# A change to a kernel

A Trainium2 kernel in Tile for eight cores. Each change is traced through the code before it is run; then its result is given, and at the end why.

## The inputs

From the reference program:

~~~python
kernel_name = 'mk_conv_preact_d1_conv_nchw768_r2_e411df'
_drawn_inputs = setup_float32
def setup_float32(seed: int=0):
    np.random.seed(seed)
    _w = jnp.asarray
    def _rec_inputs():
        import jax
        import jax.numpy as jnp
        _gk = jax.random.key(0)
        x = -0.0002221 + 1 * jax.random.normal(jax.random.fold_in(_gk, 1), (32, 384, 32, 32), jnp.float32)
        return x
    x = _rec_inputs()
    def _L0_conv_setup():
        import jax, jax.numpy as jnp
        import numpy as np
        DIM = 384
        HEADS = 12
        B, C, H, W = (32, DIM, 32, 32)
        key = jax.random.key(0)
        k1, k2, k3, k4 = jax.random.split(key, 4)
        x = jax.random.normal(k1, (B, C, H, W), dtype=jnp.float32)
        scale = 1.0 / np.sqrt(DIM)
        qkv_w = jax.random.normal(k2, (DIM, DIM), dtype=jnp.float32) * scale
        temp = jnp.ones((HEADS, 1), dtype=jnp.float32)
        out_w = jax.random.normal(k3, (DIM, DIM), dtype=jnp.float32) * scale
        out_b = jax.random.normal(k4, (DIM,), dtype=jnp.float32) * 0.01
        return {'x': x, 'qkv_w': qkv_w, 'temp': temp, 'out_w': out_w, 'out_b': out_b}
    _L0_conv_all = _L0_conv_setup()
    _L0_conv_in = {k: v for k, v in _L0_conv_all.items() if k in ('qkv_w', 'temp', 'out_w', 'out_b')}
    del _L0_conv_all
    return {'x': x, 'L0_conv_qkv_w': _L0_conv_in['qkv_w'], 'L0_conv_temp': _L0_conv_in['temp'], 'L0_conv_out_w': _L0_conv_in['out_w'], 'L0_conv_out_b': _L0_conv_in['out_b']}
def setup_float32(seed=0):
    import zlib
    import numpy as np
    out = dict(_drawn_inputs(seed))
    spreads = {'L0_conv_temp': (1.0, 0.6)}
    factors = {'L0_conv_out_b': 6.263}
    for name, (base, spread) in spreads.items():
        noise = np.random.default_rng([zlib.crc32(name.encode()), seed]).standard_normal(out[name].shape)
        drawn = base * np.exp(spread * noise) if base else spread * noise
        out[name] = jnp.asarray(drawn.astype(out[name].dtype))
    for name, factor in factors.items():
        out[name] = (out[name] * factor).astype(out[name].dtype)
    return out
def setup_inputs():
    return {k: jnp.asarray(v).astype(jnp.bfloat16) for k, v in setup_float32(0).items()}
~~~

## The kernel

This version passes the check below.

~~~python
from contextlib import ExitStack
from concourse import mybir
from concourse.libnrt import PhysicalAddress, get_dma_mask_from_physical, logical_to_physical_core_id
BF = mybir.dt.bfloat16
F32 = mybir.dt.float32
I32 = mybir.dt.int32
ET = mybir.EngineType
ALU = mybir.AluOpType
ACTF = mybir.ActivationFunctionType
AX = mybir.AxisListType
NB = 4
NLAND = 2
NWARM = 11
NPRE = 2
PIECES = [[[(0, 1), (1, 3)], [(0, 2), (2, 3)]]] * 2 + [[[(0, 3)], [(0, 2), (2, 3)]]] * (NB - 3) + [[[(0, 3)], [(0, 3)]]]
SEM = {}
FREE = 0
def pieces(b, u, s):
    return [(0, 1), (1, 2), (2, 3)] if (b, u, s) == (0, 0, 0) else PIECES[b][u]
def sender(b, s, u, k0):
    return min(s, 1) if (u, k0) == (1, 2) else s
for _b in range(NB):
    for _s in range(7):
        for _u in range(2):
            for _k, _ in pieces(_b, _u, _s):
                if sender(_b, _s, _u, _k) < _s:
                    SEM[_b, _s, _u, _k] = SEM[_b, 1, _u, _k]
                elif (_b - NLAND, _s, _u, _k) in SEM:
                    SEM[_b, _s, _u, _k] = SEM[_b - NLAND, _s, _u, _k]
                else:
                    SEM[_b, _s, _u, _k] = FREE
                    FREE += 1
def input_shard_spec():
    return {"x": (("core_a", "core_b", "hbm"), None, None, None)}
def _route(src, dst, node):
    return PhysicalAddress.from_phys(dst, node_id=node), get_dma_mask_from_physical(src, dst)
def kernel(tc, ins, outs):
    nc = tc.nc
    V, A, T, P = nc.vector, nc.scalar, nc.tensor, nc.gpsimd
    out = outs[0]
    o4 = out.rearrange("b (p k) (u v) w -> b u p k (v w)", k=3, u=2)
    x = ins["x"].rearrange("b (p k) h w -> b p k (h w)", k=3)
    with ExitStack() as es:
        cp = es.enter_context(tc.sbuf_pool(name="const", bufs=1))
        sb = es.enter_context(tc.sbuf_pool(name="sb", bufs=2))
        s1 = es.enter_context(tc.sbuf_pool(name="s1", bufs=1))
        ps = es.enter_context(tc.psum_pool(name="ps", bufs=1))
        def big(tag="e"):
            return ps.tile([128, 512], F32, tag=tag, name=tag, bufs=3)
        def small(shape, dt):
            return ps.tile(shape, dt, tag="sm", name="sm", bufs=2)
        xt = [cp.tile([128, 3, 1024], BF, name=f"x{b}") for b in range(NB)]
        land = [[cp.tile([128, 2, 1536], BF, name=f"land{r}_{s}") for s in range(7)] for r in range(NLAND)]
        qn = cp.tile([128, 3, 384], BF, name="qn")
        on = cp.tile([128, 3, 384], BF, name="on")
        tb = cp.tile([128, 12], BF, name="tb")
        bb = cp.tile([128, 3], BF, name="bb")
        for k in range(3):
            for u in range(2):
                nc.sync.dma_start(out=xt[0][:, k, u * 512:u * 512 + 512], in_=x[0, :, k, u * 512:u * 512 + 512])
        nc.sync.dma_start(out=qn[:], in_=ins["L0_conv_qkv_w"].rearrange("(j p) c -> p j c", p=128))
        nc.sync.dma_start(out=on[:], in_=ins["L0_conv_out_w"].rearrange("(p k) c -> p k c", k=3))
        nc.sync.dma_start(out=tb[:], in_=ins["L0_conv_temp"].rearrange("h o -> (h o)").partition_broadcast(128))
        nc.sync.dma_start(out=bb[:], in_=ins["L0_conv_out_b"].rearrange("(p k) -> p k", k=3))
        for b in range(1, NB):
            nc.sync.dma_start(out=xt[b][:], in_=x[b])
        ident = cp.tile([128, 128], BF, name="ident")
        G = cp.tile([128, 128], F32, name="G")
        Gd = cp.tile([128, 128], F32, name="Gd")
        Ga = cp.tile([128, 128], F32, name="Ga")
        msk = cp.tile([128, 3, 12], F32, name="msk")
        msk2 = cp.tile([128, 2, 12], F32, name="msk2")
        E = cp.tile([128, 384], BF, name="E")
        ones = cp.tile([128, 128], BF, name="ones")
        wrm = cp.tile([128, 512], BF, name="wrm")
        eps5 = cp.tile([128, 2], F32, name="eps5")
        eps8 = cp.tile([128, 24], F32, name="eps8")
        zero = cp.tile([1, 128], BF, name="zero")
        mhalf = cp.tile([128, 1], F32, name="mhalf")
        scr = cp.tile([128, 1], F32, name="scr")
        piTs = [cp.tile([128, 1024], BF, name=f"piT{i}") for i in range(2)]
        V.memset(wrm[:].bitcast(F32), 0.5)
        V.memset(scr[:], 1.0)
        V.memset(eps5[:, 0:1], 0.0)
        V.memset(eps5[:, 1:2], 1e-5)
        V.memset(eps8[:], 1e-8)
        V.memset(mhalf[:], -0.5)
        V.memset(ones[:], 1.0)
        V.memset(zero[:], 0.0)
        for t in piTs:
            V.memset(t[:].bitcast(F32), 0.0)
        ND = 2176.0 / 3072.0
        def band(t, pattern, mult, width):
            P.affine_select(out=t, in_=t, compare_op=ALU.is_ge, fill=0.0, base=0, pattern=pattern, channel_multiplier=mult)
            P.affine_select(out=t, in_=t, compare_op=ALU.is_ge, fill=0.0, base=width - 1,
                            pattern=[[-s, n] for s, n in pattern], channel_multiplier=-mult)
        P.memset(ident[:], 1.0)
        band(ident[:], [[-1, 128]], 1, 1)
        P.memset(G[:], 0.25)
        band(G[:].rearrange("p (g f) -> p g f", f=4), [[-4, 32], [0, 4]], 1, 4)
        P.tensor_scalar(out=Gd[:], in0=G[:], scalar1=ND, scalar2=None, op0=ALU.mult)
        P.tensor_scalar(out=Ga[:], in0=G[:], scalar1=1.0 / 3072.0, scalar2=None, op0=ALU.mult)
        P.memset(msk[:], 1.0)
        band(msk[:], [[128, 3], [-32, 12]], 1, 32)
        def late_consts():
            P.memset(msk2[:], 1.0)
            band(msk2[:].rearrange("p a (j h) -> p (a j) h", h=4), [[0, 6], [-32, 4]], 1, 32)
            P.memset(E[:], 1.0)
            band(E[:], [[1, 384]], -32, 32)
        bias = cp.tile([128, 3], F32, name="bias")
        maskt = cp.tile([128, 3, 12], F32, name="maskt")
        w1T = cp.tile([128, 3, 384], BF, name="w1T")
        w2T = cp.tile([128, 3, 3, 128], BF, name="w2T")
        cc = es.enter_context(tc.collective(replica_groups=[list(range(8))],
                                            shared_outs=[t[:] for lr in land for t in lr],
                                            sems=FREE + NB - NLAND))
        def warm(n, rhs=None):
            if n:
                pd = big()
                for _ in range(n):
                    T.matmul(pd[:], lhsT=wrm[:, :128], rhs=wrm[:] if rhs is None else rhs, start=True, stop=True)
        def bn(b, st, pieces, lo, hi):
            for n in range(lo, hi):
                k, a, e = pieces[n]
                V.bn_stats(out=st[:, n], in_=xt[b][:, k, a:e])
        FULL = [(k, u * 512, u * 512 + 512) for k in range(3) for u in range(2)]
        PART = [(0, 0, 512), (1, 0, 512), (1, 512, 640), (2, 0, 512), (2, 512, 1024)]
        def fold(b, st, pg):
            mv = sb.tile([128, 2], F32, name="mv")
            nm = sb.tile([128, 1], F32, name="nm")
            ve = sb.tile([128, 1], F32, name="ve")
            rs = sb.tile([128, 1], F32, name="rs")
            mh = sb.tile([128, 2], BF, name="mh")
            gs = sb.tile([128, 2], F32, name="gs")
            wp = sb.tile([128, 3, 384], BF, name="wp")
            def aggr():
                V.bn_aggr(out=mv[:], in_=st[:, 0:6 if b else 5])
            def ex2():
                V.scalar_tensor_tensor(out=mv[:, 1:2], in0=mv[:, 0:1], scalar=mv[:, 0:1], in1=mv[:, 1:2],
                                       op0=ALU.mult, op1=ALU.add)
            def group():
                if b:
                    T.matmul(pg[:], lhsT=G[:], rhs=eps5[:], start=True, stop=False)
                T.matmul(pg[:], lhsT=(G if b else Gd)[:], rhs=mv[:], start=False, stop=True)
            def evac():
                V.tensor_scalar(out=nm[:], in0=pg[:, 0:1], scalar1=pg[:, 0:1], scalar2=-1.0, op0=ALU.mult, op1=ALU.mult)
            def msq():
                V.tensor_copy(gs[:], pg[:])
            def var():
                V.tensor_scalar(out=ve[:], in0=nm[:], scalar1=(gs if b == 1 else pg)[:, 1:2], scalar2=1e-5, op0=ALU.add, op1=ALU.max)
                P.tensor_tensor(out=rs[:], in0=ve[:], in1=mhalf[:], op=ALU.pow)
            def mhi():
                V.tensor_copy(mh[:, 0:1], gs[:, 0:1])
            def mlo():
                V.tensor_tensor(out=mh[:, 1:2], in0=gs[:, 0:1], in1=mh[:, 0:1], op=ALU.subtract)
            def scale():
                for k in range(3):
                    (P if b == 1 else V).tensor_scalar(out=wp[:, k], in0=w1T[:, k], scalar1=rs[:], scalar2=None, op0=ALU.mult)
            return (wp, mh), [aggr, ex2, group, evac, msq, var, mhi, mlo, scale]
        def stats0():
            xb = xt[0]
            pg = small([128, 2], F32)
            late_consts()
            st = sb.tile([128, 6, 6], F32, name="st")
            sa = sb.tile([128, 2, 2], F32, name="sa")
            ja = s1.tile([128, 512], BF, name="ja")
            for n, (k, a, e) in enumerate([(0, 512, 1024), (1, 640, 1024)]):
                A.activation(out=ja[:, :e - a], in_=xb[:, k, a:e], func=ACTF.Identity, accum_out=sa[:, n, 0:1])
                A.activation(out=ja[:, :e - a], in_=xb[:, k, a:e], func=ACTF.Square, accum_out=sa[:, n, 1:2])
            T.matmul(pg[:], lhsT=G[:], rhs=eps5[:], start=True, stop=False)
            for n in range(2):
                T.matmul(pg[:], lhsT=Ga[:], rhs=sa[:, n], start=False, stop=False)
            def w1tr(k):
                pt = big("em"[k % 2])[:].bitcast(BF)
                for j in range(3):
                    T.transpose(pt[:, j * 128:(j + 1) * 128], qn[:, j, k:384:3], ident[:])
                A.copy(w1T[:, k], pt[:, :384])
            w1tr(0)
            bn(0, st, PART, 0, 5)
            res, steps = fold(0, st, pg)
            for f in steps[:3]:
                f()
            w1tr(1)
            w1tr(2)
            for f in steps[3:7]:
                f()
            V.tensor_copy(bias[:], bb[:])
            V.tensor_copy(maskt[:, 0], tb[:])
            steps[7]()
            for j in (2, 1, 0):
                V.tensor_tensor(out=maskt[:, j], in0=msk[:, j], in1=maskt[:, 0], op=ALU.mult)
            steps[8]()
            for j in range(3):
                pt = big("em"[j % 2])[:].bitcast(BF)
                for k in range(3):
                    T.transpose(pt[:, k * 128:(k + 1) * 128], on[:, k, j * 128:(j + 1) * 128], ident[:])
                A.mul(w2T[:, j].rearrange("p k m -> p (k m)"), pt[:, :384], -1.0)
            warm(NPRE)
            return res
        def sample(b, wp, mh, fill, more):
            xb = xt[b]
            if more:
                st1 = sb.tile([128, 6, 6], F32, name="st")
            nbn = iter(range(6))
            def stat(n=1):
                for _ in range(n if more else 0):
                    i = next(nbn)
                    bn(b + 1, st1, FULL, i, i + 1)
            w = sb.tile([128, 3, 1024], BF, name="w")
            wq = sb.tile([128, 3, 1024], BF, name="wq")
            wqT = sb.tile([128, 3, 8, 128], BF, name="wqT")
            nrm = sb.tile([128, 3, 2], F32, name="nrm")
            inv = sb.tile([128, 3], F32, name="inv")
            Bm = sb.tile([128, 3, 12], BF, name="Bm")
            nb = sb.tile([128, 3], F32, name="nb")
            pws, pts = {}, {}
            half = [slice(0, 512), slice(512, 1024)]
            def mm(j, u, ks=(0, 1, 2)):
                if 0 in ks:
                    pws[j, u] = big("em"[u])
                pw = pws[j, u]
                for k in ks:
                    T.matmul(pw[:], lhsT=wp[:, k, j * 128:(j + 1) * 128], rhs=xb[:, k, half[u]], start=(k == 0), stop=(k == 2))
            def sq(j, u):
                A.activation(out=wq[:, j, half[u]], in_=pws[j, u][:], func=ACTF.Square, bias=nb[:, j:j + 1],
                             accum_out=nrm[:, j, u:u + 1])
            def cpw(j, u, eng):
                if eng is not A:
                    eng.tensor_scalar(out=w[:, j, half[u]], in0=pws[j, u][:], scalar1=nb[:, j:j + 1], scalar2=None, op0=ALU.add)
                else:
                    A.activation(out=w[:, j, half[u]], in_=pws[j, u][:], func=ACTF.Identity, bias=nb[:, j:j + 1])
            def nadd(js):
                V.tensor_tensor(out=inv[:, js], in0=nrm[:, js, 0], in1=nrm[:, js, 1], op=ALU.add)
            def nmax(js):
                V.tensor_scalar(out=inv[:, js], in0=inv[:, js], scalar1=1e-24, scalar2=None, op0=ALU.max)
            def nboth(j):
                V.tensor_scalar(out=inv[:, j:j + 1], in0=nrm[:, j, 0:1], scalar1=nrm[:, j, 1:2], scalar2=1e-24,
                                op0=ALU.add, op1=ALU.max)
            def nrec(js):
                V.reciprocal(inv[:, js], inv[:, js])
            def nmask(js):
                n = js.stop - js.start
                V.tensor_tensor(out=Bm[:, js], in0=maskt[:, js], in1=inv[:, js].unsqueeze(2).to_broadcast([128, n, 12]),
                                op=ALU.mult)
            def tr(j):
                pt = pts[j] = big("eme"[j])[:].bitcast(BF)
                for t in range(8):
                    T.transpose(pt[:, t * 128:(t + 1) * 128], wq[:, j, t * 128:(t + 1) * 128], ident[:])
            def trc(j, eng, lo=0, hi=1024):
                o = wqT[:, j].rearrange("p t m -> p (t m)")[:, lo:hi]
                if eng is A:
                    A.copy(o, pts[j][:, lo:hi])
                else:
                    V.tensor_copy(o, pts[j][:, lo:hi])
            mm(0, 0, (0, 1))
            pb = small([128, 3, 2], F32)
            for j in range(3):
                for k in range(3):
                    T.matmul(pb[:, j], lhsT=wp[:, k, j * 128:(j + 1) * 128], rhs=mh[:], start=(k == 0), stop=(k == 2))
            mm(0, 0, (2,))
            V.tensor_reduce(out=nb[:], in_=pb[:], axis=AX.X, op=ALU.add, negate=True)
            for j, u in ((0, 1), (1, 0), (1, 1), (2, 0), (2, 1)):
                mm(j, u)
            for j in range(3):
                for u in range(2):
                    sq(j, u)
            js01, js2 = slice(0, 2), slice(2, 3)
            pss = small([128, 8, 12], F32)
            res = steps = None
            def step(i):
                if more:
                    steps[i]()
            if b:
                stat(2)
                cpw(0, 0, V)
                stat()
                cpw(0, 1, V)
                cpw(1, 0, V)
            else:
                res, steps = fold(1, st1, small([128, 2], F32))
                stat(4)
                cpw(0, 0, V)
                stat()
            nadd(js01)
            nmax(js01)
            nrec(js01)
            nmask(js01)
            if b == 0:
                stat()
            nboth(2)
            if b == 0:
                step(0)
            nrec(js2)
            nmask(js2)
            tr(0)
            if b:
                cpw(1, 1, A)
            else:
                step(1)
                cpw(0, 1, A)
                cpw(1, 0, A)
            cpw(2, 0, A)
            T.matmul(pss[:].rearrange("p t h -> p (t h)"), lhsT=zero[:], rhs=zero[:, :96], start=True, stop=False)
            for j in range(3):
                for t in range(8):
                    T.matmul(pss[:, t], lhsT=wq[:, j, t * 128:(t + 1) * 128], rhs=Bm[:, j], start=False,
                             stop=(j == 2 and t == 7))
            tr(1)
            if b == 0:
                step(2)
            tr(2)
            if b:
                trc(0, V)
            if b == 1:
                warm(2)
            mx = sb.tile([128, 8], F32, name="mx")
            V.tensor_reduce(out=mx[:], in_=pss[:], axis=AX.X, op=ALU.max)
            sc = sb.tile([128, 8, 12], F32, name="sc")
            V.tensor_tensor(out=sc[:], in0=pss[:], in1=mx[:].unsqueeze(2).to_broadcast([128, 8, 12]), op=ALU.subtract)
            A.activation(out=sc[:], in_=sc[:], func=ACTF.Exp)
            if b:
                stat()
            trc(1, A)
            if b:
                trc(2, A)
            else:
                trc(2, A, 0, 512)
            fill(False)
            cpw(2, 1, A)
            if b == 0:
                cpw(1, 1, A)
            fill(True)
            pd = small([128, 2, 12], F32)
            T.matmul(pd[:].rearrange("p a h -> p (a h)"), lhsT=G[:], rhs=eps8[:], start=True, stop=False)
            se = sb.tile([128, 8], F32, name="se")
            V.tensor_reduce(out=se[:], in_=sc[:], axis=AX.X, op=ALU.add)
            if b == 0:
                step(3)
            V.reciprocal(se[:], se[:])
            if b == 0:
                step(4)
            pi = sb.tile([128, 8, 12], BF, name="pi")
            V.tensor_tensor(out=pi[:], in0=sc[:], in1=se[:].unsqueeze(2).to_broadcast([128, 8, 12]), op=ALU.mult)
            piT = piTs[b % 2]
            ptp = small([12, 1024], BF)
            for t in range(8):
                T.transpose(ptp[:, t * 128:(t + 1) * 128], pi[:, t], ident[:])
            if b:
                stat()
            else:
                step(5)
                trc(0, V)
                trc(2, V, 512, 1024)
            V.tensor_copy(piT[0:12, :512], ptp[:, :512])
            if b:
                A.copy(piT[0:12, 512:], ptp[:, 512:])
                stat()
            else:
                V.tensor_copy(piT[0:12, 512:], ptp[:, 512:])
            y = sb.tile([128, 3, 1024], BF, name="y")
            ot = sb.tile([128, 2, 3, 512], BF, name="ot")
            pps, pos, pbs = {}, {}, {}
            pooled = more
            def expand(u, j):
                pps[u, j] = big()
                T.matmul(pps[u, j][:], lhsT=E[:, j * 128:(j + 1) * 128], rhs=piT[:, half[u]], start=True, stop=True)
            def resid(u, k):
                pos[u, k] = big("m")
                if u == 0 or not pooled:
                    T.matmul(pos[u, k][:], lhsT=ident[:], rhs=xb[:, k, half[u]], start=True, stop=False)
            def pe(u, j):
                pbs[u, j] = sb.tile([128, 512], BF, tag="pb", name="pb", bufs=4)
                if b:
                    A.mul(pbs[u, j][:], pps[u, j][:], na[:, j:j + 1])
                else:
                    A.copy(pbs[u, j][:], pps[u, j][:])
            def ym(u, j):
                V.tensor_tensor(out=y[:, j, half[u]], in0=w[:, j, half[u]], in1=pbs[u, j][:], op=ALU.mult)
            def yd(u, j):
                V.scalar_tensor_tensor(out=y[:, j, half[u]], in0=pps[u, j][:], scalar=na[:, j:j + 1], in1=w[:, j, half[u]],
                                       op0=ALU.mult, op1=ALU.mult)
            def mm2(u, k, js):
                if u == 1:
                    resid(1, k)
                for j in js:
                    T.matmul(pos[u, k][:], lhsT=ow[:, j, k], rhs=y[:, j, half[u]],
                             start=(pooled and u == 1 and j == js[0]), stop=(j == js[-1]))
            def ev(u, k):
                if u == 1 and pooled:
                    tmp = sb.tile([128, 512], BF, tag="tmp", name="tmp", bufs=3)
                    A.activation(out=tmp[:], in_=pos[u, k][:], func=ACTF.Identity, bias=bias[:, k:k + 1])
                    P.tensor_tensor(out=ot[:, u, k], in0=tmp[:], in1=xb[:, k, half[u]], op=ALU.add)
                else:
                    A.activation(out=ot[:, u, k], in_=pos[u, k][:], func=ACTF.Identity, bias=bias[:, k:k + 1])
            for t in range(8):
                T.matmul(pd[:], lhsT=ones[:], rhs=pi[:, t].unsqueeze(1).to_broadcast([128, 2, 12]), start=False, stop=False)
            for j in (0, 1, 2) if b else (1, 0, 2):
                for t in range(8):
                    T.matmul(pd[:, 0, 4 * j:4 * j + 4], lhsT=wqT[:, j, t], rhs=pi[:, t, 4 * j:4 * j + 4],
                             start=False, stop=(j == 2 and t == 7))
            for j in range(3):
                expand(0, j)
            if b:
                for k in range(3):
                    resid(0, k)
            else:
                for j in range(3):
                    pe(0, j)
                for k in range(2):
                    resid(0, k)
                    expand(1, k)
            dm = sb.tile([128, 2, 3, 4], F32, name="dm")
            ds = sb.tile([128, 2, 3], F32, name="ds")
            na = sb.tile([128, 3], F32, name="na")
            if b and more:
                res, steps = fold(b + 1, st1, small([128, 2], F32))
            V.tensor_tensor(out=dm[:].rearrange("p a j h -> p a (j h)"), in0=pd[:], in1=msk2[:], op=ALU.mult)
            if b:
                step(0)
            V.tensor_reduce(out=ds[:], in_=dm[:], axis=AX.X, op=ALU.add)
            if b:
                step(1)
            V.reciprocal(na[:], ds[:, 0])
            V.tensor_tensor(out=na[:], in0=ds[:, 1], in1=na[:], op=ALU.mult)
            if b == 0:
                ow = s1.tile([128, 3, 3, 128], BF, name="ow")
                def fw(j, ks, eng):
                    if eng is A:
                        A.mul(ow[:, j, ks], w2T[:, j, ks], na[:, j:j + 1])
                    else:
                        V.tensor_scalar(out=ow[:, j, ks], in0=w2T[:, j, ks], scalar1=na[:, j:j + 1], scalar2=None, op0=ALU.mult)
                k0, k12 = slice(0, 1), slice(1, 3)
                js = (0, 1, 2)
                fw(0, k0, V)
                fw(1, k0, V)
                ym(0, 0)
                ym(0, 1)
                fw(2, k0, A)
                ym(0, 2)
                for j in js:
                    T.matmul(pos[0, 0][:], lhsT=ow[:, j, 0], rhs=y[:, j, half[0]], start=False, stop=(j == 2))
                expand(1, 2)
                fw(2, k12, A)
                fw(0, k12, V)
                fw(1, k12, V)
                pe(1, 0)
                V.tensor_tensor(out=y[:, 2, half[1]], in0=pps[1, 2][:], in1=w[:, 2, half[1]], op=ALU.mult)
                step(6)
                ev(0, 0)
                mm2(0, 1, js)
                pe(1, 1)
                ym(1, 0)
                step(7)
                ym(1, 1)
                step(8)
                ev(0, 1)
                resid(0, 2)
                mm2(0, 2, js)
                ev(0, 2)
            else:
                ow = w2T
                js = (1, 0, 2)
                yd(0, 1)
                for j in (0, 2):
                    pe(0, j)
                step(2)
                step(3)
                ym(0, 0)
                step(4)
                ym(0, 2)
                step(5)
                expand(1, 1)
                for n, j in enumerate(js):
                    T.matmul(pos[0, 0][:], lhsT=ow[:, j, 0], rhs=y[:, j, half[0]], start=False, stop=(j == js[-1]))
                    if n < 2:
                        expand(1, (0, 2)[n])
                pe(1, 0)
                pe(1, 2)
                ev(0, 0)
                yd(1, 1)
                step(6)
                ym(1, 0)
                step(7)
                ym(1, 2)
                step(8)
                for k in (1, 2):
                    mm2(0, k, js)
                    ev(0, k)
            exchange(b, ot, PIECES[b][:1])
            for k in range(2):
                mm2(1, k, js)
                ev(1, k)
            def rest(evac):
                if evac:
                    ev(1, 2)
                    exchange(b, ot, [[], PIECES[b][1][1:] if more else PIECES[b][1]])
                else:
                    mm2(1, 2, js)
            if more:
                exchange(b, ot, [[], PIECES[b][1][:1]])
            else:
                rest(False)
                rest(True)
            return ot, rest, res
        def exchange(b, ot, halves):
            lr = land[b % NLAND]
            parts = [(u, k0, k1) for u, hs in enumerate(halves) for k0, k1 in hs]
            for arm in tc.SwitchCoreId([ET.Pool, ET.SP]):
                me = arm.logical % 8
                six = range(1, 7)
                base = arm.logical - me
                def own(u, k0, k1):
                    nc.sync.dma_start(out=o4[b, u, :, k0:k1], in_=ot[:, u, k0:k1])
                def engines(s):
                    src = logical_to_physical_core_id(base + 1 + s, arm.node_id_4)
                    return bin(get_dma_mask_from_physical(src, arm.pa.phys)).count("1")
                def got(s, u, k0, k1):
                    piece = lr[s][:, u, k0 * 512:k1 * 512]
                    for p0, p1 in pieces(b, u, s):
                        senders = [r for r in range(7) if sender(b, r, u, p0) == s]
                        if senders and k0 <= p0 and p1 <= k1:
                            cc.wait_inc(cc.sems[SEM[b, s, u, p0]], sum(engines(r) for r in senders),
                                        acquire=[lr[r][:, u, p0 * 512:p1 * 512] for r in senders])
                    nc.sync.dma_start(out=o4[4 * (s + 1) + b, u, :, k0:k1],
                                      in_=piece.rearrange("p (k f) -> p k f", f=512))
                if me == 0:
                    if b == 0 and parts[0][0] == 0:
                        cc.wait_entry_barrier(synchronizes=[])
                        own(0, 0, 1)
                        got(0, 0, 0, 1)
                        own(0, 1, 2)
                        got(0, 0, 1, 2)
                        own(0, 2, 3)
                        got(0, 0, 2, 3)
                        for p in parts:
                            for s in six:
                                got(s, *p)
                    else:
                        for p in parts:
                            own(*p)
                        for p in parts:
                            got(0, *p)
                        for p in parts:
                            for s in six:
                                got(s, *p)
                        if parts[-1] == (1, 2, 3) and 0 < b <= NB - NLAND:
                            for s in range(7):
                                dst = logical_to_physical_core_id(base + 1 + s, arm.node_id_4)
                                pa, mask = _route(arm.pa.phys, dst, arm.node_id_4)
                                cc.remote_sem_update(cc.sems[FREE + b - 1], pid=pa.pnc, routing_id=pa.rid,
                                                     dma_engine_mask=mask & -mask, release=[land[(b - 1) % NLAND][s][:]])
                else:
                    dst = logical_to_physical_core_id(base, arm.node_id_4)
                    pa, mask = _route(arm.pa.phys, dst, arm.node_id_4)
                    if b >= NLAND and parts[0][0] == 0:
                        cc.wait_inc(cc.sems[FREE + b - NLAND], 1, acquire=[], block_collective=True)
                    for u, k0, k1 in [(u, *p) for u, a, e in parts for p in pieces(b, u, me - 1) if a <= p[0] and p[1] <= e]:
                        cc.remote_dma(lr[me - 1][:, u, k0 * 512:k1 * 512], ot[:, u, k0:k1].rearrange("p k f -> p (k f)"),
                                      remote_sem=cc.sems[SEM[b, me - 1, u, k0]], pid=pa.pnc,
                                      routing_id=pa.rid, dma_engine_mask=mask)
        with tc.manual_schedule(engines={ET.PE, ET.Activation, ET.DVE, ET.Pool}):
            A.activation(out=scr[:], in_=scr[:], func=ACTF.Exp)
            warm(NWARM)
            nxt = stats0()
            fill = lambda evac: None
            for b in range(NB):
                ot, rest, nxt = sample(b, *nxt, fill, b + 1 < NB)
                fill = rest or (lambda evac: None)
~~~

## The check

Each version is built for the chip and then run in the instruction-level simulator with its race detector on. The run must end, and the outputs must be finite and agree with the reference within bounds. A version can fail by a data race, a semaphore race, a deadlock, NaN or inf, wrong values, a read of memory that it has not written, or a refusal by the build. The simulator fills memory that was never written with NaN and refuses most reads of bytes that still belong to an earlier tile. Tile gives a tile its slot at its first write; tiles of one tag take their slots in the order in which the code first writes them, while other ready work may be reordered; a deadlock over slots is found when the kernel is built. The race detector takes semaphore waits and drains, with what follows from them, as order. Queue order serves between TensorE's matmuls and transposes, except in the row-tile case below; on another engine it does not order a compute instruction's write after an earlier compute instruction's read, whatever the distance. It also counts as data races, when nothing orders them, two engines on one PSUM bank and 32-partition quadrant, reads included; two matmuls from different row tiles of one tiling mode into one bank and quadrant; and two Pool instructions in which different Q7 cores both read or both write the same 16 partitions, the cores being counted from each operand's start partition. A wait on an engine's compute instruction covers its earlier compute instructions. Most reads of SBUF or PSUM bytes last written under another tensor's name are refused, padding included.

## Change 1, to the kernel above

~~~diff
--- before.py
+++ after.py
@@ -12,11 +12,14 @@
 NLAND = 2
 NWARM = 11
 NPRE = 2
-PIECES = [[[(0, 1), (1, 3)], [(0, 2), (2, 3)]]] * 2 + [[[(0, 3)], [(0, 2), (2, 3)]]] * (NB - 3) + [[[(0, 3)], [(0, 3)]]]
 SEM = {}
 FREE = 0
 def pieces(b, u, s):
-    return [(0, 1), (1, 2), (2, 3)] if (b, u, s) == (0, 0, 0) else PIECES[b][u]
+    if u:
+        return [(0, 2), (2, 3)] if b + 1 < NB else [(0, 3)]
+    if s == 0:
+        return [(0, 1), (1, 3)] if b else [(0, 1), (1, 2), (2, 3)]
+    return [(0, 3)] if b else [(0, 1), (1, 3)]
 def sender(b, s, u, k0):
     return min(s, 1) if (u, k0) == (1, 2) else s
 for _b in range(NB):
@@ -312,7 +315,7 @@
             if b:
                 trc(0, V)
             if b == 1:
-                warm(2)
+                warm(1)
             mx = sb.tile([128, 8], F32, name="mx")
             V.tensor_reduce(out=mx[:], in_=pss[:], axis=AX.X, op=ALU.max)
             sc = sb.tile([128, 8, 12], F32, name="sc")
@@ -360,13 +363,13 @@
             y = sb.tile([128, 3, 1024], BF, name="y")
             ot = sb.tile([128, 2, 3, 512], BF, name="ot")
             pps, pos, pbs = {}, {}, {}
-            pooled = more
+            pooled = [(1, 0), (1, 1)] if more else []
             def expand(u, j):
                 pps[u, j] = big()
                 T.matmul(pps[u, j][:], lhsT=E[:, j * 128:(j + 1) * 128], rhs=piT[:, half[u]], start=True, stop=True)
             def resid(u, k):
                 pos[u, k] = big("m")
-                if u == 0 or not pooled:
+                if (u, k) not in pooled:
                     T.matmul(pos[u, k][:], lhsT=ident[:], rhs=xb[:, k, half[u]], start=True, stop=False)
             def pe(u, j):
                 pbs[u, j] = sb.tile([128, 512], BF, tag="pb", name="pb", bufs=4)
@@ -384,9 +387,9 @@
                     resid(1, k)
                 for j in js:
                     T.matmul(pos[u, k][:], lhsT=ow[:, j, k], rhs=y[:, j, half[u]],
-                             start=(pooled and u == 1 and j == js[0]), stop=(j == js[-1]))
+                             start=((u, k) in pooled and j == js[0]), stop=(j == js[-1]))
             def ev(u, k):
-                if u == 1 and pooled:
+                if (u, k) in pooled:
                     tmp = sb.tile([128, 512], BF, tag="tmp", name="tmp", bufs=3)
                     A.activation(out=tmp[:], in_=pos[u, k][:], func=ACTF.Identity, bias=bias[:, k:k + 1])
                     P.tensor_tensor(out=ot[:, u, k], in0=tmp[:], in1=xb[:, k, half[u]], op=ALU.add)
@@ -486,25 +489,26 @@
                 for k in (1, 2):
                     mm2(0, k, js)
                     ev(0, k)
-            exchange(b, ot, PIECES[b][:1])
+            exchange(b, ot, (0, 0, 3))
             for k in range(2):
                 mm2(1, k, js)
                 ev(1, k)
             def rest(evac):
                 if evac:
                     ev(1, 2)
-                    exchange(b, ot, [[], PIECES[b][1][1:] if more else PIECES[b][1]])
+                    exchange(b, ot, (1, 2, 3) if more else (1, 0, 3))
                 else:
                     mm2(1, 2, js)
             if more:
-                exchange(b, ot, [[], PIECES[b][1][:1]])
+                exchange(b, ot, (1, 0, 2))
             else:
                 rest(False)
                 rest(True)
             return ot, rest, res
-        def exchange(b, ot, halves):
+        def exchange(b, ot, part):
             lr = land[b % NLAND]
-            parts = [(u, k0, k1) for u, hs in enumerate(halves) for k0, k1 in hs]
+            def cut(s):
+                return [(part[0], k0, k1) for k0, k1 in pieces(b, part[0], s) if part[1] <= k0 and k1 <= part[2]]
             for arm in tc.SwitchCoreId([ET.Pool, ET.SP]):
                 me = arm.logical % 8
                 six = range(1, 7)
@@ -524,7 +528,7 @@
                     nc.sync.dma_start(out=o4[4 * (s + 1) + b, u, :, k0:k1],
                                       in_=piece.rearrange("p (k f) -> p k f", f=512))
                 if me == 0:
-                    if b == 0 and parts[0][0] == 0:
+                    if part == (0, 0, 3) and b == 0:
                         cc.wait_entry_barrier(synchronizes=[])
                         own(0, 0, 1)
                         got(0, 0, 0, 1)
@@ -532,29 +536,26 @@
                         got(0, 0, 1, 2)
                         own(0, 2, 3)
                         got(0, 0, 2, 3)
-                        for p in parts:
-                            for s in six:
-                                got(s, *p)
                     else:
-                        for p in parts:
+                        for p in cut(0):
                             own(*p)
-                        for p in parts:
+                        for p in cut(0):
                             got(0, *p)
-                        for p in parts:
-                            for s in six:
-                                got(s, *p)
-                        if parts[-1] == (1, 2, 3) and 0 < b <= NB - NLAND:
-                            for s in range(7):
-                                dst = logical_to_physical_core_id(base + 1 + s, arm.node_id_4)
-                                pa, mask = _route(arm.pa.phys, dst, arm.node_id_4)
-                                cc.remote_sem_update(cc.sems[FREE + b - 1], pid=pa.pnc, routing_id=pa.rid,
-                                                     dma_engine_mask=mask & -mask, release=[land[(b - 1) % NLAND][s][:]])
+                    for p in cut(1):
+                        for s in six:
+                            got(s, *p)
+                    if part == (1, 2, 3) and 0 < b <= NB - NLAND:
+                        for s in range(7):
+                            dst = logical_to_physical_core_id(base + 1 + s, arm.node_id_4)
+                            pa, mask = _route(arm.pa.phys, dst, arm.node_id_4)
+                            cc.remote_sem_update(cc.sems[FREE + b - 1], pid=pa.pnc, routing_id=pa.rid,
+                                             dma_engine_mask=mask & -mask, release=[land[(b - 1) % NLAND][s][:]])
                 else:
                     dst = logical_to_physical_core_id(base, arm.node_id_4)
                     pa, mask = _route(arm.pa.phys, dst, arm.node_id_4)
-                    if b >= NLAND and parts[0][0] == 0:
+                    if b >= NLAND and part == (0, 0, 3):
                         cc.wait_inc(cc.sems[FREE + b - NLAND], 1, acquire=[], block_collective=True)
-                    for u, k0, k1 in [(u, *p) for u, a, e in parts for p in pieces(b, u, me - 1) if a <= p[0] and p[1] <= e]:
+                    for u, k0, k1 in cut(me - 1):
                         cc.remote_dma(lr[me - 1][:, u, k0 * 512:k1 * 512], ot[:, u, k0:k1].rearrange("p k f -> p (k f)"),
                                       remote_sem=cc.sems[SEM[b, me - 1, u, k0]], pid=pa.pnc,
                                       routing_id=pa.rid, dma_engine_mask=mask)
~~~

### Trace

1. Hunks in the diff's order.
 - `PIECES` goes and `pieces(b, u, s)` computes the cuts itself. This reaches `SEM`, `FREE`, `sems=FREE + NB - NLAND`, and the `land` slices.
 - `warm(2)` becomes `warm(1)` at b == 1: one "e" tile, one matmul fewer.
 - `pooled` becomes a list of (u, k). `resid`, `mm2` and `ev` test membership, touching "m" PSUM tiles, `tmp`, `ot` and the Pool add.
 - The three `exchange` calls pass one tuple `part`.
 - `exchange` gets `cut(s)`. The core-0 loops and the send loop are rewritten on it; the credit `remote_sem_update` and the credit wait now test `part`.

2. `pieces`, by hand with NB = 4. For u = 1: `[(0, 2), (2, 3)]` at b = 0, 1, 2 and `[(0, 3)]` at b = 3, as the old table had. For u = 0, s = 0: three single cuts at b = 0, and `(0,1),(1,3)` at b = 1, 2, 3 (old: the same at b = 1, `(0,3)` at b = 2, 3). For u = 0, s > 0: `(0,1),(1,3)` at b = 0, `(0,3)` afterwards (old b = 1: two cuts). Every list tiles 0..3 without a gap or overlap.

3. `SEM`, by hand.
 - b = 0: s = 0 takes 3 + 2 = 5; s = 1 takes 2 + 2 = 4; each of s = 2..6 takes 3, since k = 2 of u = 1 maps to `SEM[_b, 1, _u, _k]`. Sum 24.
 - b = 1: s = 0 takes 4, s = 1 takes 3, s = 2..6 take 2 each. Sum 17, so FREE = 41.
 - b = 2: keys (0,0,0) and (0,0,1) for s = 0, (s,0,0) for the rest, and the u = 1 keys all exist at b = 0, so nothing new.
 - b = 3: s = 0 keys (0,0,0), (0,0,1), the others (s,0,0), and (s,1,0), all exist at b = 1. Nothing new.

 `sems` is 41 + 2 = 43; the old table gave 24 + 23 + 2 = 49. Credit indices FREE + 0 and FREE + 1 are 41 and 42, within 43. The smaller total follows from fewer cuts at b = 1.

4. Does each wait match its increments? The sender runs `for u, k0, k1 in cut(me - 1)` and signals `SEM[b, me - 1, u, k0]`; core 0 runs `got(s, *p)`, which waits on `SEM[b, s, u, p0]` for each piece inside the requested range.
 - b = 0, part (0,0,3): core 1 sends three cuts, and core 0 waits for them in `got(0, 0, 0, 1)`, `got(0, 0, 1, 2)`, `got(0, 0, 2, 3)`. Core 4 (s = 3) sends (0,1) and (1,3); core 0 takes `cut(1)`, which lists the same two.
 - b = 1, same part: core 1 sends (0,1),(1,3), and core 0 uses `cut(0)`. Core 4 sends (0,3); `cut(1)` gives (0,0,3) and one wait.
 - b = 2, part (1,0,2): (0,2) lies inside and (2,3) is filtered by `k1 <= part[2]`. Part (1,2,3): (0,2) fails `part[1] <= k0`, and (2,3) remains.
 - b = 3, part (1,0,3): (0,3) on both sides.

 `cut(1)` stands for all of s = 1..6 because `pieces` distinguishes only s == 0. The count `sum(engines(r) for r in senders)` depends on the route, not the width, so widening a cut to 1536 columns does not change it. The counts agree.

5. The shared semaphore at (u, k0) = (1, 2): `sender` returns 1 for s = 1..6. At s = 1 core 0 waits for all six sums and acquires all six slices. At s = 2..6 `senders` is empty and no wait is emitted, but `for s in six` starts at 1, so their reads come after the acquire. s = 0 has its own semaphore and wait. Closed by `acquire=[lr[r][:, u, p0 * 512:p1 * 512] for r in senders]`.

6. Could the newly reused `SEM[2, 0, 0, 1]` (the semaphore of `SEM[0, 0, 0, 1]`) take b = 2 increments before b = 0's wait is met? At b = 2 core 1 first executes `cc.wait_inc(cc.sems[FREE + b - NLAND], 1, ..., block_collective=True)`, now under `part == (0, 0, 3)`, which is the first exchange of each sample. Its increment is core 0's `remote_sem_update` at b = 1, `part == (1, 2, 3)`, releasing `land[0][s]`. That call comes from `rest(True)` of sample 1, run inside sample 2 as `fill(True)`; all of b = 0's `got` calls, including its own (1,2,3) run in sample 1, stand earlier. b = 3 reuses `SEM[1, 0, 0, 1]` behind index 42, sent at b = 2. Increments and waits are separated by the credit.

7. Is there a cycle over credits? Core 0 sends credit 41 after waiting for b = 0 and b = 1 pieces only; the senders produce those without any credit, since `b >= NLAND` is false. Credit 42 needs b = 2 pieces, which need credit 41. The chain has no loop. The dedented `for p in cut(1)` and the credit block remain under `if me == 0`, so both the b = 0 branch and the `else` reach them; the credit test still excludes b = 0 and b = 3.

8. Coverage of `out`: `own` for u = 0 runs three explicit cuts at b = 0, else `cut(0)` = (0,1),(1,3). For u = 1 it gets (0,2) then (2,3), or (0,3). Each `got` writes `o4[4 * (s + 1) + b, ...]` over the cuts that `pieces` gives for its s. No element is missing or written twice, and each landed slice is written by its remote DMA before the acquire.

9. `pooled`. With more true, (1,2) is out of the list, so `resid(1, 2)` issues the identity matmul with `start=True, stop=False`, and the three product matmuls carry `start=((u, k) in pooled and j == js[0])` = False. The Trainium skill states that a first matmul with the flag clears the bank's bits and later ones accumulate; exactly one starter exists. For (1,0),(1,1) the first j starts and `resid` issues nothing. For u = 0 the starter is in `resid(0, k)`: at b = 0 k = 0, 1 early and k = 2 before `mm2(0, 2, js)`; at b > 0 all three early. At b = 3 the list is empty and every group starts in `resid`.

10. Is the residual counted once for (1,2)? `ev(1, 2)` now takes the else arm and writes `ot[:, 1, 2]` as psum plus bias, without the Pool add. The identity matmul supplies x. Once only. The operands are bf16 SBUF into an fp32 512-column bank, legal as in u = 0.

11. Slots: `pos[1, 2]` was taken by `big("m")` in `resid` before as well; only its first writer changes, at the same point of the PE stream in `fill(False)`. In sample b + 1, "m" held pws (0,1), (1,1), (2,1), then `pts[1]`; `pos[1, 2]` needs the slot of pws (1,1). Its readers are `sq(1, 1)` and `cpw(1, 1, A)`, issued before `fill` when b is nonzero, and `fill` is a no-op at b = 0. `cpw(2, 1, A)` after `fill(False)` touches another slot. No new cycle. `xb` there is the closure's `xt[b]`, loaded once and never rewritten; `y` of sample b is still held by its second buffer, as the new `y` is written later.

12. `tmp` now has two users per sample with `bufs=3`; one Pool add disappears and the `ot` transfer then depends on the ACT write, which Tile tracks. `warm(1)` keeps its single "e" tile, never read.

13. Leftover names: every printed use of `PIECES` and `parts` inside `exchange` is replaced; `bn`'s `pieces` is a parameter. `cut` closes over `part` and `b`, both parameters.

14. Nothing found fails. The riskiest new access is the second use of `SEM[0, 0, 0, 1]` and of the land slice at b = 2, closed by the credit wait under `part == (0, 0, 3)`; next is the `start` flag for (1,2), closed by `resid(1, k)`. The forecast is a pass, with residual doubt only in unseen collective internals.

Verdict before the run: it passes the check (chance of passing: 91 in 100).

### Result

The version passed the check.

## Why change 1 passed

A near version failed with a semaphore race:

~~~text
concourse.bass_interp.WorkerRaceCondition: Worker process crashed during simulation: 2 (exit code 1), 3 (exit code 1), 4 (exit code 1), 5 (exit code 1), 6 (exit code 1), 8 (exit code 1)
Worker 2 raised bass_rust.SemaphoreRace: core 0 (I-15015) increments semaphore 142:collective_41_88 from 1 to 2 and is ordered neither after Pool (I-131212)'s wait for it >= 1 nor after core 0 (I-9688) (incremented it to 1), which that wait counted: on hardware it may land first and be what that wait saw instead.
(The other workers' errors are in this exception's `raised`, and on stderr.)
~~~

From that version to this one:

~~~diff
--- before.py
+++ after.py
@@ -117,5 +117,5 @@
         cc = es.enter_context(tc.collective(replica_groups=[list(range(8))],
                                             shared_outs=[t[:] for lr in land for t in lr],
-                                            sems=FREE + 1))
+                                            sems=FREE + NB - NLAND))
         def warm(n, rhs=None):
             if n:
@@ -549,5 +549,5 @@
                             dst = logical_to_physical_core_id(base + 1 + s, arm.node_id_4)
                             pa, mask = _route(arm.pa.phys, dst, arm.node_id_4)
-                            cc.remote_sem_update(cc.sems[FREE], pid=pa.pnc, routing_id=pa.rid,
+                            cc.remote_sem_update(cc.sems[FREE + b - 1], pid=pa.pnc, routing_id=pa.rid,
                                              dma_engine_mask=mask & -mask, release=[land[(b - 1) % NLAND][s][:]])
                 else:
@@ -555,5 +555,5 @@
                     pa, mask = _route(arm.pa.phys, dst, arm.node_id_4)
                     if b >= NLAND and part == (0, 0, 3):
-                        cc.wait_inc(cc.sems[FREE], 1, acquire=[], block_collective=True)
+                        cc.wait_inc(cc.sems[FREE + b - NLAND], 1, acquire=[], block_collective=True)
                     for u, k0, k1 in cut(me - 1):
                         cc.remote_dma(lr[me - 1][:, u, k0 * 512:k1 * 512], ot[:, u, k0:k1].rearrange("p k f -> p (k f)"),
~~~

The easiest break is in the credits that let the seven senders refill a landing buffer. The near version put both on `cc.sems[FREE]`. Core 0 signals at b = 1 with `land[0]` in `release=` and at b = 2 with `land[1]`; each sender waits at b = 2 and b = 3.

The second credit follows core 0's reads of `land[1]`, which hold b = 1 data that was sent without any credit. Core 0's piece waits hold no engine, so nothing ties that credit to the sender's first wait, nor to the first credit's landing.

That fits the message: I-15015 raises `collective_41_88` from 1 to 2, unordered after the wait for >= 1 and after I-9688. Likely I-9688 is the b = 1 update and I-15015 the b = 2 one; index 41 is `FREE`.

The passing code signals `cc.sems[FREE + b - 1]`, waits on `cc.sems[FREE + b - NLAND]`, and allocates `FREE + NB - NLAND` = 43 semaphores. Slots 41 and 42 each get one increment and one wait per sender, so no other credit can meet that wait. The deciding rule comes from the message: another core's increment that a wait did not count is a race when it is ordered neither after that wait nor after the increments that the wait counted.

On a chip. No chip run of this version is shown, and a pass in the simulator leaves that open.

The trace in hindsight. The forecast was right. Step 3 recorded the deciding fact, "Credit indices FREE + 0 and FREE + 1 are 41 and 42", but no step asked what one shared credit slot would do.

Step 7 is false twice. "Credit 42 needs b = 2 pieces": its `release=` is `land[(b - 1) % NLAND]`, which is `land[1]` with b = 1 pieces. "Core 0 sends credit 41 after waiting for b = 0 and b = 1 pieces": it releases `land[0]`, b = 0 pieces only. The other piece waits do not hold it.

The sums recount: 24 + 17 = 41, and 43 semaphores. `collective_41_88` likely confirms the 41. The pass settles step 14's doubt about collective internals for the simulator.

To carry over. When credits for successive buffers travel by remote semaphore updates, check whether anything orders the second update after the receiver's wait for the first or after the first update's landing; if only the `release=` of another buffer holds it back, add such an order or give each credit its own semaphore.
